# A change to a kernel

A Trainium2 kernel in raw Bass. Each change is traced through the code before it is run; then its result is given, and at the end why.

## The inputs

From the reference program:

~~~python
kernel_name = 'mk_cond_resid_d4_seqx_r2_c4d35f'
~~~

The reference program's inputs, by name, type and shape:

~~~text
x: float32 [16, 512, 512]
cond_1024: float32 [16, 512]
L0_cond_W1: float32 [512, 512]
L0_cond_b1: float32 [512]
L0_cond_W2: float32 [512, 512]
L0_cond_b2: float32 [512]
L1_cond_Wx: float32 [512, 512]
L1_cond_Wh: float32 [512, 512]
L1_cond_b: float32 [512]
L2_cond_W_f: float32 [512, 512]
L2_cond_b_f: float32 [512]
L2_cond_W_i: float32 [512, 512]
L2_cond_b_i: float32 [512]
L2_cond_W_h: float32 [512, 512]
L2_cond_b_h: float32 [512]
L3_cond_base_layer: float32 [512, 512]
L3_cond_w1: float32 [512, 512]
L3_cond_b1: float32 [512]
L3_cond_w2: float32 [512, 8192]
L3_cond_b2: float32 [8192]
L3_cond_ln_g: float32 [512]
L3_cond_ln_b: float32 [512]
~~~

## The kernel

This version passes the check below. Parts that the changes do not touch are left out, as marked.

~~~python
from contextlib import ExitStack
import concourse.bass as bass
from concourse import mybir
P = 128
B, T, D = 16, 512, 512
C = D // P
TS = 32
NBLK = T // TS
TOK = B * TS
RANK = 8
PADB = 32
EPS2 = 1e-8
# ... lines 13 to 19 left out
QUOTA = 6
# ... lines 21 to 23 left out
LAST_GROUPS = [("f", 0), ("i", 0), ("c", 0), ("f", 1), ("i", 1), ("c", 1), ("f", 2), ("i", 2), ("f", 3), ("i", 3), ("c", 2), ("c", 3)]
# ... lines 25 to 49 left out
def build(nc, x, cond, W1, b1, W2, b2, Wx, Wh, bx, Wf, bf, Wi, bi, Wc, bc, base, w1, c1, w2, c2, ln_g, ln_b, out):
    with ExitStack() as keep:
        def sb(name, shape, dt=F32):
            return keep.enter_context(nc.sbuf_tensor(name, shape, dt))
        ident = sb("ident", [P, P])
        condT = sb("condT", [P, C, PADB])
        x2_d, g_d, n_d = (nc.dram_tensor(s, [B, P, C, T], F32, kind="Internal").ap() for s in ("x2_d", "g_d", "n_d"))
        xa_d = nc.dram_tensor("xa_d", [RANK, B, D], F32, kind="Internal").ap()
        xb_d = nc.dram_tensor("xb_d", [B, 2 * RANK, D], F32, kind="Internal").ap()
        xnat = sb("xnat", [P, C, D])
        xnew = sb("xnew", [P, C, TOK])
        xt0 = sb("xt0", [P, C, TOK])
        xw = [sb(f"xw{q}", [P, TS, C, B]) for q in range(2)]
        hbuf = sb("hbuf", [P, TS, C, B])
        wx_hi, wx_lo = sb("wx_hi", [P, C, D], F32R), sb("wx_lo", [P, C, D], F32R)
# ... lines 65 to 73 stand in the diff
def by_chunk(steps):
    return steps[:].rearrange("p t c b -> p (t c b)").rearrange("p (c d) -> p c d", c=C)
def recurrence(nc, v):
# ... lines 77 to 82 stand in the diff
            return ctx.enter_context(nc.sbuf_tensor(name, shape, dt))
        def ps(name, shape):
            return ctx.enter_context(nc.psum_tensor(name, shape, F32))
        def sem(name):
            return ctx.enter_context(nc.semaphore(name))
        split = {k: (sb(f"{k}_hi", [P, C, D], F32R), sb(f"{k}_lo", [P, C, D], F32R)) for k in "fic"}
        split["x"] = v["wx_hi"], v["wx_lo"]
        wh_hi, wh_lo = (b[:].bitcast(F16).rearrange("p e (f d) -> p (e f) d", d=D) for b in (Sb, Pb))
        whs = sb("whs", [P, 4])
        sbx = sb("sbx", [P, C])
# ... lines 93 to 95 left out
        xt = [v["xt0"], U0]
        with ExitStack() as late:
            g_last, n_last = (late.enter_context(nc.sbuf_tensor(s, [P, C, TOK], F32)) for s in ("g_last", "n_last"))
        x1hi, x1lo = sb("x1hi", [P, C, TOK], F32R), sb("x1lo", [P, C, TOK], F32R)
        with ExitStack() as early:
            stage = [early.enter_context(nc.sbuf_tensor(f"stage{e}", [P, C, D], F32)) for e in range(2)]
# ... lines 102 to 119 left out
        raw = {"1": by_chunk(hbuf), "2": by_chunk(xw[1]), "f": stage[0][:], "i": stage[1][:],
               "c": gates[:, 0:C]}
        wT1, wT2, wx, wh, w1h = xt[1][:], gn[:], xt[0][:], gates[:, 0:C], by_chunk(xw[1])
# ... lines 123 to 125 left out
        crow, cent, ae = sb("crow", [B, D]), sb("cent", [B, D]), sb("ae", [B, D])
        lng, lnb = sb("lng", [B, D]), sb("lnb", [B, D])
        row = sb("row", [1, 3, D])
        ones = sb("ones", [1, PADB])
        stat = sb("stat", [B, 4])
        aeT = sb("aeT", [P, C, PADB])
        sg, hg, zs = (sb(s, [P, P]) for s in ("sg", "hg", "zs"))
        hT, hgT = sb("hT", [P, C, PADB]), sb("hgT", [P, C, PADB])
        (d_cond, d_w1, d_w2, d_wx, d_wh, d_f, d_i, d_c, d_rows, d_ln, d_h1, d_bias, d_c2) = (
            sem("p_" + s) for s in "d_cond d_w1 d_w2 d_wx d_wh d_f d_i d_c d_rows d_ln d_h1 d_bias d_c2".split())
        d_ring, d_lr = [sem(f"p_d_ring{e}") for e in range(3)], [sem(f"p_d_lr{e}") for e in range(2)]
        (s_id, s_one, s_pad, s_cols, s_colsT, s_wt, s_w1T, s_w1Tv, s_w2T, s_w2Tv, s_z, s_zc, s_v, s_sg, s_turn, s_turned, s_ln, s_ae,
         s_mx, s_amx, s_wh, s_wxh, s_wxl, s_wt3, s_w3h, s_w3l, s_hyp, s_lr) = (
# ... lines 139 to 147 stand in the diff
         s_gs, s_r, s_fr, s_in, s_g, s_n, s_h0) = (
            sem("r_" + s) for s in ("s_tr s_x1 s_x1h s_x1l s_mv s_xp s_xw s_rec s_pre0 s_pre s_h s_hs s_x2 s_x2h s_x2l s_f s_i s_c s_fs s_is "
                                    "s_gs s_r s_fr s_in s_g s_n s_h0").split())
        UP = C
        def cnt(j, per, pos):
            i, q = j
            return i * (2 * per) + (q * per + pos)
        def nxt(j):
            return (j[0], 1) if j[1] == 0 else (j[0] + 1, 0)
        def prv(j):
            return (j[0], 0) if j[1] == 1 else (j[0] - 1, 1)
        FIRST, LAST = (0, 0), (NBLK // 2 - 1, 1)
        def first(j, n=0):
            return isinstance(j[0], int) and 2 * j[0] + j[1] == n
        block = ctx.enter_context(nc.Block())
        @block.sync
        def _(sp):
            def load_x(t0):
                for a in range(C):
                    sp.dma_start(xnat[:, a, :], x[a * P // TS:(a + 1) * P // TS, bass.ds(t0, TS), :]).then_inc(d_x, 16)
            def spill(dst, src, b, m, done):
                sp.dma_start(dst[:, :, m, bass.ds(b[0] * (2 * TS) + b[1] * TS, TS)].rearrange("b p t -> p b t"),
                             src.rearrange("p (b t) -> p b t", t=TS)).then_inc(done, 16)
            def spill_x2(b):
                sp.wait_ge(s_x2, cnt(b, C, C))
                for m in range(C):
                    spill(x2_d, xt[b[1]][:, m, :], b, m, d_x2)
            def spill_gn(b, m):
                sp.wait_ge(s_g, cnt(b, C, UP + m + 1))
                spill(g_d, gst[:, m % 2, :], b, m, d_g[m % 2])
                sp.wait_ge(s_n, cnt(b, C, UP + m + 1))
                spill(n_d, nst[:, m % 2, :], b, m, d_n[m % 2])
# ... lines 180 to 189 left out
            def weight(dst, src, done):
                sp.dma_start(dst, src.rearrange("(c p) d -> p c d", p=P)).then_inc(done, 16)
            def as_row(src):
                return src.rearrange("(a d) -> a d", a=1)
            def unit(u):
# ... lines 195 to 199 left out
                sp.dma_start(ring[u % 3], v["w2"][k * P:(k + 1) * P, g * C * D:(g + 1) * C * D]).then_inc(d_ring[u % 3], 16)
            def factors_out(g):
                sp.wait_ge(s_lr, g + 1)
                for e in range(C):
                    src, d0 = lr[g % 2][e * PADB:e * PADB + B], (g % 2 * C + e) * (D // RANK)
                    if g < 2:
                        sp.dma_start(xa_d[:, :, d0:d0 + D // RANK].rearrange("r b d -> b r d"), src).then_inc(d_lr[g % 2], 16)
                    else:
                        for copy in range(2):
                            sp.dma_start(xb_d[:, copy * RANK:(copy + 1) * RANK, d0:d0 + D // RANK], src).then_inc(d_lr[g % 2], 16)
            sp.dma_start(crow[:], v["cond"]).then_inc(d_cond, 16)
            weight(raw["1"], v["W1"], d_w1)
            weight(raw["2"], v["W2"], d_w2)
            for n, k in enumerate(("b1", "b2", "c1")):
                sp.dma_start(row[:, n, :], as_row(v[k])).then_inc(d_rows, 16)
            weight(wx, v["Wx"], d_wx)
            for dst, k in ((lng, "ln_g"), (lnb, "ln_b")):
                sp.dma_start(dst[:], as_row(v[k]).to_broadcast([B, D])).then_inc(d_ln, 16)
            load_x(0)
            weight(wh, v["Wh"], d_wh)
            sp.dma_start(sbx[:], v["bx"].rearrange("(c p) -> p c", p=P), allow_slow_non_contiguous=True).then_inc(d_bias, 16)
            sp.wait_ge(s_wt, 2 * C)
            weight(w1h, v["w1"], d_h1)
            weight(raw["f"], v["Wf"], d_f)
            weight(raw["i"], v["Wi"], d_i)
            sp.wait_ge(s_tr, C)
            load_x(TS)
            sp.wait_ge(s_wh, 8)
            sp.wait_ge(s_z, 3)
            weight(raw["c"], v["Wc"], d_c)
            for k, w in (("f", "bf"), ("i", "bi"), ("c", "bc")):
                sp.dma_start(bias[k][:], v[w].rearrange("(c p) -> p c", p=P), allow_slow_non_contiguous=True).then_inc(d_bias, 16)
            for g in range(C):
                for e in range(C):
                    q = g * C + e
                    sp.dma_start(c2s[e * PADB:(e + 1) * PADB, g, :],
                                 as_row(v["c2"][q * D:(q + 1) * D]).to_broadcast([PADB, D])).then_inc(d_c2, 16)
            sp.wait_ge(s_tr, C * 2)
            load_x(2 * TS)
# ... lines 239 to 242 left out
            sp.wait_ge(s_tr, C * 3)
            load_x(3 * TS)
            factors_out(C - 1)
            spill_x2(FIRST)
            with sp.Fori(0, NBLK // 2 - 2) as i:
                for j, ahead in (((i, 1), 4), ((i + 1, 0), 5)):
                    middle(j, i * (2 * TS) + ahead * TS)
                    head(nxt(j))
            i = NBLK // 2 - 2
            middle((i, 1), 0)
# ... lines 253 to 272 stand in the diff
                sp.wait_ge(s_n, cnt(LAST, C, UP + m + 1))
                spill(n_d, n_last[:, m, :], LAST, m, d_last)
            sp.wait_ge(d_x, 16 * C * (NBLK + 1))
            for e in range(2):
                sp.wait_ge(d_lr[e], 16 * C * 3)
            sp.wait_ge(d_bias, 64)
        @block.tensor
        def _(pe):
            def transpose(p, m, a):
                if m == 0 and a == 0:
                    pe.wait_ge(d_x, cnt(p, 16 * C, 16 * C))
                if a == 0 and (m >= 2 or not first(p)):
                    pe.wait_ge(s_x1, cnt(p, C, m - 1))
                done = nc.tensor.transpose(trb[m % 2][:, a * P:(a + 1) * P], xnat[:, a, m * P:(m + 1) * P], ident[:])
                if a == C - 1:
                    done.then_inc(s_tr, 1)
            def step(j, t):
                pe.wait_ge(s_hs, cnt(j, TS, t + 1))
# ... lines 291 to 319 left out
            def group_mms(kind, m):
                hi, lo = split[kind]
                ahi, alo = (x1hi, x1lo) if kind == "x" else (x2hi, x2lo)
                return [(w[:, k, m * P:(m + 1) * P], a[:, k, :]) for k in range(C) for w, a in ((hi, ahi), (lo, ahi), (hi, alo))]
            def group_part(n, lo, hi, p, b):
                kind, m = GROUPS[n]
                if lo == 0:
                    if kind == "x":
                        pe.wait_ge(s_x1h, cnt(p, C, C))
                        pe.wait_ge(s_x1l, cnt(p, C, C))
                    else:
                        pe.wait_ge(s_x2h, cnt(b, C, C))
                        pe.wait_ge(s_x2l, cnt(b, C, C))
# ... lines 333 to 335 left out
                if hi == GM:
                    last.then_inc({"x": s_xp, "f": s_f, "i": s_i, "c": s_c}[kind], 1)
# ... lines 338 to 346 left out
            def factor_piece(u):
# ... lines 348 to 355 left out
                for e in range(C):
                    last = nc.tensor.matmul(lrp[g][e * PADB:(e + 1) * PADB, :], hgT[:, k, :], ring[u % 3][:, e * D:(e + 1) * D],
                                            start=(k == 0), stop=(k == C - 1), tile_position=(0, e * PADB))
                last.then_inc(s_hyp, 1)
            def first_block():
                at = 0
                for t in range(TS):
                    step(FIRST, t)
                    if t == 1:
                        pe.wait_ge(s_sg, 3)
                        nc.tensor.transpose(z, hg[:], ident[:]).then_inc(s_turn, 1)
# ... lines 367 to 373 left out
                    if t >= X_STEP and at < C * GM:
                        n, begin = at // GM, at % GM
# ... lines 376 to 381 left out
            def steps(j, lo, hi, l2=True, prep=True):
                b = prv(j) if not first(j) else None
                for t in range(lo, hi):
# ... lines 385 to 387 left out
                    at, end = t * QUOTA, (t + 1) * QUOTA
# ... lines 389 to 402 left out
            def turn_weight(src, c, dst, done):
                for r in range(C):
                    last = nc.tensor.transpose(dst[:, r * P:(r + 1) * P], src[:, r, c * P:(c + 1) * P], ident[:])
                last.then_inc(done, 1)
# ... lines 407 to 477 left out
            for n, (kind, m) in enumerate(LAST_GROUPS):
# ... lines 479 to 483 left out
                for e in range(2 * C):
                    if n == 0 and e % 2 == 0:
                        pe.wait_ge(s_x2h, cnt(LAST, C, e // 2 + 1))
                    nc.tensor.matmul(bank[n % 4][:], split[kind][e % 2][:, e // 2, m * P:(m + 1) * P], x2hi[:, e // 2, :], start=(e == 0), stop=False)
                if n == 0:
                    pe.wait_ge(s_x2l, cnt(LAST, C, C // 2))
# ... lines 490 to 494 left out
        def _(act):
# ... lines 496 to 498 left out
            def tanh(j, t):
                act.wait_ge(s_pre, cnt(j, TS, t + 1))
# ... lines 501 to 503 left out
                nc.scalar.activation(hbuf[:, t], pre[:], ACT.Tanh, scale=unscale).then_inc(s_h, 1)
            def x1_high(p, m):
                act.wait_ge(s_x1, cnt(p, C, m + 1))
                if not first(p):
                    act.wait_ge(s_xp, cnt(prv(p), C, C))
                nc.scalar.copy(x1hi[:, m, :], xnew[:, m, :]).then_inc(s_x1h, 1)
            def move(p, m):
                if not first(p) and not first(p, 1):
                    act.wait_ge(d_x2, cnt(p, 16 * C, -16 * C))
                    act.wait_ge(s_x2l, cnt(p, C, -C))
                act.wait_ge(s_x1, cnt(p, C, m + 1))
                nc.scalar.copy(xt[p[1]][:, m, :], xnew[:, m, :]).then_inc(s_mv, 1)
            def x2_high(b, m):
                act.wait_ge(s_x2, cnt(b, C, C))
                act.wait_ge(s_c, cnt(b, C, C))
                nc.scalar.copy(x2hi[:, m, :], xt[b[1]][:, m, :]).then_inc(s_x2h, 1)
            def input_products(p, m):
                act.wait_ge(s_xp, cnt(p, C, m + 1))
                nc.scalar.activation(xw[p[1]][:, :, m, :].rearrange("p t b -> p b t"), bank[m][:].rearrange("p (b t) -> p b t", t=TS),
                                     ACT.Identity, bias=sbx[:, m:m + 1], scale=whs[:, 2:3]).then_inc(s_xw, 1)
            def gate(b, kind, m, n=None):
                n = GROUPS.index((kind, m)) if n is None else n
                made, done, buf = (s_f, s_fs, fbuf) if kind == "f" else (s_i, s_is, ibuf)
                act.wait_ge(made, cnt(b, C, m + 1))
                act.wait_ge(s_g if kind == "f" else s_n, cnt(b, C, UP + m - 1))
                nc.scalar.activation(buf[:, m % 2, :], bank[n % 4][:], ACT.Sigmoid, bias=bias[kind][:, m:m + 1]).then_inc(done, 1)
            def forget_share(b, m):
                act.wait_ge(s_fr, cnt(b, C, UP + m + 1))
                if first(b, NBLK - 1):
                    dst = g_last[:, m, :]
                else:
                    act.wait_ge(d_g[m % 2], cnt(b, 16 * C // 2, 16 * (m // 2) + 16))
                    dst = gst[:, m % 2, :]
                nc.scalar.activation(dst, fbuf[:, m % 2, :], ACT.Copy, bias=EPS2).then_inc(s_g, 1)
            def weight_high(n):
                act.wait_ge(s_wt3, n + 1)
                nc.scalar.copy(split["fic"[n // C]][0][:, n % C, :], bank[n % 4][:]).then_inc(s_w3h, 1)
            def first_block():
                for t in range(TS):
# ... lines 543 to 577 left out
            for c in (0, 2):
                act.wait_ge(s_wt, c + 1)
                nc.scalar.copy(wT1[:, c, :], bank[c][:]).then_inc(s_w1T, 1)
            act.wait_ge(s_z, 1)
            nc.scalar.activation(sg[:], z, ACT.Sigmoid).then_inc(s_sg, 1)
            for c in (0, 2):
                act.wait_ge(s_wt, C + c + 1)
                nc.scalar.copy(wT2[:, c, :], bank[c][:]).then_inc(s_w2T, 1)
            act.wait_ge(d_wx, 16)
            for c in range(C):
                nc.scalar.copy(split["x"][0][:, c, :], wx[:, c, :]).then_inc(s_wxh, 1)
# ... lines 589 to 606 left out
            steps((0, 1), 0, HEAD, l2=False)
            with act.Fori(0, NBLK // 2 - 1) as i:
                sigmoid_table()
                for j in ((i, 1), (i + 1, 0)):
                    steps(j, HEAD, TS)
                    steps(nxt(j), 0, HEAD)
            sigmoid_table()
            steps(LAST, HEAD, TS, prep=False)
            for m in range(C):
                x2_high(LAST, m)
# ... lines 617 to 641 stand in the diff
                pool.wait_ge(s_x1h, cnt(p, C, m + 1))
                nc.gpsimd.tensor_tensor(x1lo[:, m, :], xnew[:, m, :], x1hi[:, m, :].bitcast(F32), ALU.subtract).then_inc(s_x1l, 1)
            def x2_low(b, m):
                pool.wait_ge(s_x2h, cnt(b, C, m + 1))
                nc.gpsimd.tensor_tensor(x2lo[:, m, :], xt[b[1]][:, m, :], x2hi[:, m, :].bitcast(F32), ALU.subtract).then_inc(s_x2l, 1)
            def add_h(j, s):
                pool.wait_ge(s_h, cnt(j, 2 * TS, 2 * STAGE * (s + 1)))
                if s == 0:
                    pool.wait_ge(s_mv, cnt(j, C, C))
                xs = xt[j[1]][:].rearrange("p c (b t) -> p c b t", t=TS)[:, :, :, s * STAGE:(s + 1) * STAGE]
                nc.gpsimd.tensor_tensor(xs, xs, hbuf[:, s * STAGE:(s + 1) * STAGE].rearrange("p t c b -> p c b t"), ALU.add).then_inc(s_x2, 1)
            def shares(b, m):
                pool.wait_ge(s_r, cnt(b, C * PIECES, PIECES * (m + 1)))
                nc.gpsimd.tensor_tensor(ibuf[:, m % 2, :], ibuf[:, m % 2, :], rbuf[:, m % 2, :], ALU.mult).then_inc(s_in, 1)
                forget_part(b, m)
            def forget_part(b, m):
                pool.wait_ge(s_r, cnt(b, C * PIECES, PIECES * (m + 1)))
                nc.gpsimd.tensor_tensor(fbuf[:, m % 2, :], fbuf[:, m % 2, :], rbuf[:, m % 2, :], ALU.mult).then_inc(s_fr, 1)
# ... lines 660 to 686 left out
            nc.gpsimd.memset(ident[:], 0.0).then_inc(s_id, 1)
            nc.gpsimd.memset(ones[:], 1.0).then_inc(s_one, 1)
            pool.wait_ge(s_id, 1)
            nc.gpsimd.affine_select(out=ident[:], in_=ident[:], compare_op=ALU.not_equal, fill=1.0, base=0,
                                    pattern=[[-1, P]], channel_multiplier=1).then_inc(s_id, 1)
            for c in range(C):
                pool.wait_ge(s_wxh, c + 1)
                nc.gpsimd.tensor_tensor(split["x"][1][:, c, :], wx[:, c, :], split["x"][0][:, c, :].bitcast(F32), ALU.subtract).then_inc(s_wxl, 1)
# ... lines 695 to 702 left out
            with pool.Fori(0, NBLK // 2 - 1) as i:
# ... lines 704 to 706 left out
            middle(LAST, prep=False)
            for m in range(C // 2):
                x2_low(LAST, m)
            shares(prv(LAST), C - 1)
            def first_u(m):
                if m == 0:
                    pool.wait_ge(d_x2, 16 * C * NBLK)
                    pool.wait_ge(s_x2h, C * NBLK)
                    pool.wait_ge(s_lowd, C // 2)
                    pool.wait_ge(s_xc, 1)
                pool.wait_ge(s_nc, m + 1)
                pool.wait_ge(s_bS, m + 1)
                nc.gpsimd.tensor_tensor(U0[:, m, :], nin[0][:, m, :], Sb[:, m % 2, :], ALU.mult).then_inc(s_bu, 1)
            def first_x(m):
# ... lines 721 to 734 stand in the diff
                first_x(m)
            pool.wait_ge(d_last, 16 * 2 * C)
        @block.vector
        def _(dve):
            def x1_gated(p, m):
                dve.wait_ge(s_tr, cnt(p, C, m + 1))
                if not first(p):
                    dve.wait_ge(s_mv, cnt(prv(p), C, m + 1))
                    dve.wait_ge(s_x1l, cnt(prv(p), C, C if first(p, 1) else m + 1))
                nc.vector.tensor_tensor(xnew[:, m, :].rearrange("p (b t) -> p b t", t=TS), trb[m % 2][:].rearrange("p (b t) -> p b t", t=TS),
                                        gate2[:, m, :].unsqueeze(2).to_broadcast([P, B, TS]), ALU.mult).then_inc(s_x1, 1)
            def gate_sum(b, m):
# ... lines 747 to 750 left out
                nc.vector.scalar_tensor_tensor(rbuf[:, m % 2, :], fbuf[:, m % 2, :], EPS2, ibuf[:, m % 2, :], ALU.add, ALU.add).then_inc(s_gs, 1)
# ... lines 752 to 756 left out
            def new_info(b, m, n=None):
                n = GROUPS.index(("c", m)) if n is None else n
                dve.wait_ge(s_c, cnt(b, C, UP + m + 1))
                dve.wait_ge(s_in, cnt(b, C, UP + m + 1))
                if first(b, NBLK - 1):
                    dst = n_last[:, m, :]
                else:
                    dve.wait_ge(d_n[m % 2], cnt(b, 16 * C // 2, 16 * (m // 2) + 16))
                    dst = nst[:, m % 2, :]
                nc.vector.scalar_tensor_tensor(dst, bank[n % 4][:], bias["c"][:, m:m + 1], ibuf[:, m % 2, :],
                                               ALU.add, ALU.mult).then_inc(s_n, 1)
            def work(j, t, item, l2, prep):
# ... lines 769 to 772 left out
                elif l2 and (t >= HEAD or not first(j)):
# ... lines 774 to 778 left out
                    else:
                        new_info(b, m)
            def weight_low(n):
                dve.wait_ge(s_w3h, n + 1)
                nc.vector.tensor_tensor(split["fic"[n // C]][1][:, n % C, :], bank[n % 4][:], split["fic"[n // C]][0][:, n % C, :].bitcast(F32),
                                        ALU.subtract).then_inc(s_w3l, 1)
            def factors(g):
                dve.wait_ge(s_hyp, C * (g + 1))
                dve.wait_ge(d_c2, 16 * C * C)
                if g >= 2:
                    dve.wait_ge(d_lr[g % 2], 16 * C)
                nc.vector.tensor_tensor(lr[g % 2], lrp[g][:].rearrange("p (d r) -> p r d", r=RANK),
                                        c2s[:, g, :].rearrange("p (d r) -> p r d", r=RANK), ALU.add).then_inc(s_lr, 1)
            def first_work(item):
# ... lines 793 to 803 left out
                else:
                    for e in range(2):
                        dve.wait_ge(d_lr[e], 16 * C * 3)
            def steps(j, lo, hi, l2=True, prep=True, early=DVE_EARLY, late=DVE_LATE, work=work):
                for t in range(lo, hi):
                    if t == 0:
                        dve.wait_ge(s_xw, cnt(j, C, C))
                    dve.wait_ge(s_rec, cnt(j, TS, t + 1))
                    nc.vector.tensor_tensor(pre0[:], rec[:, :, 0, :], xw[j[1]][:, t], ALU.add).then_inc(s_pre0, 1)
                    dve.wait_ge(s_pre0, cnt(j, TS, t + 1))
                    nc.vector.tensor_tensor(pre[:], rec[:, :, 1, :], pre0[:], ALU.add).then_inc(s_pre, 1)
                    for item in early.get(t, []):
                        work(j, t, item, l2, prep)
                    dve.wait_ge(s_h, cnt(j, 2 * TS, 2 * t + 2))
                    nc.vector.tensor_tensor(hs[:, :, 1, :], hbuf[:, t], hs[:, :, 0, :], ALU.subtract).then_inc(s_hs, 1)
# ... lines 819 to 825 left out
            for n, s in enumerate((s_c, s_fs, s_is, s_fr, s_in, s_g, s_n)):
                nc.vector.memset(pre0[:, 0, n:n + 1], 0.0).then_inc(s, UP)
            for n, s in enumerate(d_g + d_n):
                nc.vector.memset(pre0[:, 1, n:n + 1], 0.0).then_inc(s, 16)
            dve.wait_ge(d_cond, 16)
            nc.vector.tensor_reduce(stat[:, 0:1], crow[:], axis=AX.X, op=ALU.add).then_inc(s_ln, 1)
            dve.wait_ge(s_ln, 1)
            nc.vector.scalar_tensor_tensor(cent[:], stat[:, 0:1].to_broadcast([B, D]), -1.0 / D, crow[:], ALU.mult, ALU.add).then_inc(s_ln, 1)
# ... lines 834 to 837 left out
            nc.vector.tensor_scalar(stat[:, 2:3], stat[:, 1:2], 1.0 / D, LN_EPS, ALU.mult, ALU.add).then_inc(s_ln, 1)
# ... lines 839 to 844 left out
            nc.vector.tensor_tensor(hg[:], z, sg[:], ALU.mult).then_inc(s_v, 1)
# ... lines 846 to 852 left out
            nc.vector.scalar_tensor_tensor(cent[:], cent[:], stat[:, 0:1], lng[:], ALU.mult, ALU.mult).then_inc(s_ln, 1)
            dve.wait_ge(s_ln, 7)
            nc.vector.tensor_tensor(ae[:], cent[:], lnb[:], ALU.add).then_inc(s_ae, 1)
            dve.wait_ge(s_turn, 2)
            by_batch = turned.rearrange("p (c b) -> p c b", c=C)[:, :, 0:B]
            nc.vector.tensor_scalar(gate2[:], by_batch, 2.0, None, ALU.add).then_inc(s_turned, 1)
# ... lines 859 to 865 left out
            for m in range(2, C):
                dve.wait_ge(s_x1h, m + 1)
                nc.vector.tensor_tensor(x1lo[:, m, :], xnew[:, m, :], x1hi[:, m, :].bitcast(F32), ALU.subtract).then_inc(s_x1l, 1)
# ... lines 869 to 873 left out
            nc.vector.tensor_scalar(whs[:, 3:4], whs[:, 0:1], 2.0 ** -14, None, ALU.mult).then_inc(s_wh, 1)
            nc.vector.tensor_scalar(whs[:, 1:2].bitcast(I32), whs[:, 0:1].bitcast(I32), -1, 254 << 23, ALU.mult, ALU.add).then_inc(s_wh, 1)
            dve.wait_ge(s_wh, 4)
            nc.vector.tensor_scalar(whs[:, 2:3], whs[:, 1:2], 2.0 ** 14, None, ALU.mult).then_inc(s_wh, 1)
            dve.wait_ge(s_wh, 5)
            nc.vector.tensor_scalar(wh_hi, wh, whs[:, 2:3], None, ALU.mult).then_inc(s_wh, 1)
            dve.wait_ge(s_wh, 6)
            nc.vector.scalar_tensor_tensor(wh_lo, wh, whs[:, 2:3], wh_hi, ALU.mult, ALU.subtract).then_inc(s_wh, 1)
# ... lines 882 to 884 left out
            nc.vector.tensor_scalar(sbx[:], sbx[:], whs[:, 2:3], None, ALU.mult).then_inc(s_wh, 1)
            dve.wait_ge(s_turn, 3)
            nc.vector.tensor_scalar(h0wh[:], by_batch, whs[:, 2:3], None, ALU.mult).then_inc(s_turned, 1)
            dve.wait_ge(s_xw, C)
            dve.wait_ge(s_turned, 3)
            nc.vector.tensor_tensor(xw[0][:, 0], xw[0][:, 0], h0wh[:], ALU.add).then_inc(s_h0, 1)
            dve.wait_ge(s_h0, 1)
            steps(FIRST, 0, TS, early=DVE_FIRST_EARLY, late=DVE_FIRST_LATE, work=lambda j, t, item, l2, prep: first_work(item))
            steps((0, 1), 0, HEAD, early={}, late=DVE_SECOND_LATE, work=lambda j, t, item, l2, prep: first_work(item))
            with dve.Fori(0, NBLK // 2 - 1) as i:
                for j in ((i, 1), (i + 1, 0)):
                    steps(j, HEAD, TS)
                    steps(nxt(j), 0, HEAD)
            steps(LAST, HEAD, TS, prep=False)
            for m in range(C // 2, C):
                dve.wait_ge(s_x2h, cnt(LAST, C, m + 1))
                nc.vector.tensor_tensor(x2lo[:, m, :], xt[1][:, m, :], x2hi[:, m, :].bitcast(F32), ALU.subtract).then_inc(s_lowd, 1)
            for t in range(HEAD):
                for item in DVE_EARLY.get(t, []) + DVE_LATE.get(t, []):
# ... lines 904 to 915 stand in the diff
                    dve.wait_ge(s_bu, m - 1)
                nc.vector.tensor_tensor_scan(Sb[:, m % 2, ::-1], gin[0][:, m, ::-1], zero, 1.0, ALU.mult, ALU.add).then_inc(s_bS, 1)
                if m >= 2:
                    dve.wait_ge(s_bx, m - 1)
                nc.vector.tensor_tensor_scan(Pb[:, m % 2, :], gin[0][:, m, :], zero, condT[:, m, 0:1], ALU.mult, ALU.add).then_inc(s_bP, 1)
            def first_sum(m):
                dve.wait_ge(s_bu, m + 1)
                nc.vector.tensor_tensor_scan(U0[:, m, :], one, U0[:, m, :], 0.0, ALU.mult, ALU.add).then_inc(s_bH, 1)
# ... lines 924 to 959 stand in the diff
    x2_d, g_d, n_d, xa_d, xb_d, d_x2, d_last = (v[k] for k in "x2_d g_d n_d xa_d xb_d d_x2 d_last".split())
    with ExitStack() as ctx:
        def sb(name, shape, dt=F32):
            return ctx.enter_context(nc.sbuf_tensor(name, shape, dt))
        def ps(name, shape):
            return ctx.enter_context(nc.psum_tensor(name, shape, F32))
        def sem(name):
            return ctx.enter_context(nc.semaphore(name))
        NT = T // P
        PAIR = 2 * RANK
        GRP = 32
        YR = 2 * GRP + PAIR
        LOW_BY_DVE = 2
        U = [U0, sb("U1", [P, C, T])]
# ... lines 974 to 980 stand in the diff
        xbs = [sb(f"xbs{q}", [YR, D], F32R) for q in range(2)]
        ys = [sb(f"ys{q}", [YR, T], F32R) for q in range(2)]
        oout = sb("oout", [P, NT, D])
        start = sb("start", [P, 32])
# ... lines 985 to 991 stand in the diff
         s_yp, s_yh, s_yl, s_op, s_o) = (
            sem("t_" + s) for s in ("s_zero s_xat s_xah s_xal s_xag s_P s_S s_u s_xp s_H s_x3 s_x3h s_lowd s_lowp s_xbh s_xbl "
                                    "s_yp s_yh s_yl s_op s_o").split())
        def cnt(b, per, pos):
            i, q = b
            return i * (2 * per) + (q * per + pos)
        def nxt(b):
            return (b[0], 1) if b[1] == 0 else (b[0] + 1, 0)
        def number(b):
            return b[0] * 2 + b[1]
        def grp(tile, g, n=PAIR):
            return tile[g * GRP:g * GRP + n, :]
        block = ctx.enter_context(nc.Block())
        @block.sync
        def _(sp):
            streams = ((gin, g_d, d_g), (nin, n_d, d_n), (xin, x2_d, d_x))
            def load(q, b):
                for dst, src, done in streams:
                    sp.dma_start(dst[q], src[bass.ds(b, 1)].rearrange("a p c t -> (a p) c t")).then_inc(done[q], 16)
            def load_factor(q, b):
                for g in range(3):
                    sp.dma_start(grp(xbr[q], g), xb_d[bass.ds(b, 1), :, :].rearrange("a r d -> (a r) d")).then_inc(d_xb[q], 16)
            def load_ahead(b):
                sp.wait_ge(s_P, cnt(b, C, C))
                sp.wait_ge(s_S, cnt(b, C, C))
                sp.wait_ge(s_u, cnt(b, C, C))
                sp.wait_ge(s_xp, cnt(b, C, C))
                load(b[1], number(b) + 2)
                sp.wait_ge(s_xbl, cnt(b, 1, 1))
                load_factor(b[1], number(b) + 2)
            def store(b):
# ... lines 1023 to 1029 stand in the diff
            load_factor(0, 0)
            load_factor(1, 1)
            sp.wait_ge(d_last, 16 * 2 * C)
            load_ahead((0, 0))
            with sp.Fori(0, B // 2 - 2) as i:
                for q in range(2):
                    load_ahead(nxt((i, q)))
                    store((i, q))
            load_ahead((B // 2 - 2, 1))
            for q in range(2):
                store((B // 2 - 2, q))
            for q in range(2):
                store((B // 2 - 1, q))
            for t in range(NT):
                sp.wait_ge(d_out[t], 16 * (B + 1))
        @block.vector
        def _(dve):
            def scans(b, m):
                q = b[1]
                if m == 0:
                    dve.wait_ge(d_g[q], b[0] * 16 + 16)
                dve.wait_ge(s_u, cnt(b, C, m - 1))
                nc.vector.tensor_tensor_scan(Sb[:, m % 2, ::-1], gin[q][:, m, ::-1], zero, 1.0, ALU.mult, ALU.add).then_inc(s_S, 1)
                dve.wait_ge(s_xp, cnt(b, C, m - 1))
                nc.vector.tensor_tensor_scan(Pb[:, m % 2, :], gin[q][:, m, :], zero, condT[:, m, bass.ds(number(b), 1)],
                                             ALU.mult, ALU.add).then_inc(s_P, 1)
            def sum_u(b, m):
                dve.wait_ge(s_u, cnt(b, C, m + 1))
                nc.vector.tensor_tensor_scan(U[b[1]][:, m, :], one, U[b[1]][:, m, :], 0.0, ALU.mult, ALU.add).then_inc(s_H, 1)
            def add_sum(b, m):
                dve.wait_ge(s_xp, cnt(b, C, m + 1))
                dve.wait_ge(s_H, cnt(b, C, m + 1))
                nc.vector.tensor_tensor(X[b[1]][:, m, :], X[b[1]][:, m, :], U[b[1]][:, m, :], ALU.add).then_inc(s_x3, 1)
            def x3_low(b, m):
                dve.wait_ge(s_x3h, cnt(b, C, m + 1))
                nc.vector.tensor_tensor(x3lo[b[1]][:, m, :], X[b[1]][:, m, :], x3hi[b[1]][:, m, :].bitcast(F32), ALU.subtract).then_inc(s_lowd, 1)
            def factor_low(b):
                dve.wait_ge(s_xbh, cnt(b, 1, 1))
                nc.vector.tensor_tensor(grp(xbs[b[1]], 1), grp(xbr[b[1]], 1), grp(xbs[b[1]], 1).bitcast(F32), ALU.subtract).then_inc(s_xbl, 1)
            def y_low(b):
                dve.wait_ge(s_yh, cnt(b, 1, 1))
                nc.vector.tensor_tensor(grp(ys[b[1]], 2), grp(yp[b[1]], 2), grp(ys[b[1]], 2).bitcast(F32), ALU.subtract).then_inc(s_yl, 1)
            def body(b, ahead=True, behind=None):
                for m in range(C):
                    if ahead:
                        scans(nxt(b), m)
                    sum_u(b, m)
                    if m == 1 and behind:
                        y_low(behind)
                    if m == C - 1:
                        factor_low(b)
# ... lines 1081 to 1087 stand in the diff
                x3_low((0, 0), m)
            dve.wait_ge(s_xah, 1)
            nc.vector.tensor_tensor(xa[:, :, :, RANK:PAIR], xat[:].rearrange("p c r b -> p c b r"),
                                    xa[:, :, :, 0:RANK].bitcast(F32), ALU.subtract).then_inc(s_xal, 1)
            factor_low((0, 0))
            for m in range(C):
                scans((0, 1), m)
            with dve.Fori(0, B // 2 - 1) as i:
                body((i, 1), True, (i, 0))
                body((i + 1, 0), True, (i, 1))
            body((B // 2 - 1, 1), False, (B // 2 - 1, 0))
            y_low((B // 2 - 1, 1))
        @block.gpsimd
        def _(pool):
            def times_n(b, m):
                q = b[1]
                if m == 0:
                    pool.wait_ge(d_n[q], b[0] * 16 + 16)
                pool.wait_ge(s_S, cnt(b, C, m + 1))
                nc.gpsimd.tensor_tensor(U[q][:, m, :], nin[q][:, m, :], Sb[:, m % 2, :], ALU.mult).then_inc(s_u, 1)
            def add_P(b, m):
                q = b[1]
                if m == 0:
                    pool.wait_ge(d_x[q], b[0] * 16 + 16)
                pool.wait_ge(s_P, cnt(b, C, m + 1))
                nc.gpsimd.tensor_tensor(X[q][:, m, :], xin[q][:, m, :], Pb[:, m % 2, :], ALU.add).then_inc(s_xp, 1)
            def x3_low(b, m):
                pool.wait_ge(s_x3h, cnt(b, C, m + 1))
                nc.gpsimd.tensor_tensor(x3lo[b[1]][:, m, :], X[b[1]][:, m, :], x3hi[b[1]][:, m, :].bitcast(F32), ALU.subtract).then_inc(s_lowp, 1)
            def body(b, ahead=True, before=None):
                if before:
                    pool.wait_ge(s_x3, cnt(before, C, C))
# ... lines 1120 to 1139 left out
        def _(act):
            def free(b):
                act.wait_ge(s_op, cnt(b, NT, NT))
            def x3_high(b, m):
                act.wait_ge(s_x3, cnt(b, C, m + 1))
                nc.scalar.copy(x3hi[b[1]][:, m, :], X[b[1]][:, m, :]).then_inc(s_x3h, 1)
            def factor_high(b):
                act.wait_ge(d_xb[b[1]], b[0] * 48 + 48)
                nc.scalar.copy(xbs[b[1]][:], xbr[b[1]][:]).then_inc(s_xbh, 1)
            def factor_groups(b):
                nc.scalar.copy(xag[b[1]][:].rearrange("p c (g r) -> p c g r", r=GRP)[:, :, :, 0:PAIR],
                               xa[:, :, bass.ds(number(b), 1), :].to_broadcast([P, C, 3, PAIR])).then_inc(s_xag, 1)
            def y_high(b):
                act.wait_ge(s_yp, cnt(b, 1, 1))
                nc.scalar.copy(ys[b[1]][:], yp[b[1]][0:YR, :]).then_inc(s_yh, 1)
            def put_out(b, t):
                act.wait_ge(s_op, cnt(b, NT, 2 * NT + t + 1))
                act.wait_ge(d_out[t], number(b) * 16 + 16)
                nc.scalar.copy(oout[:, t, :], outp[t][:]).then_inc(s_o, 1)
# ... lines 1159 to 1171 left out
            nc.scalar.copy(xa[:, :, :, 0:RANK], xat[:].rearrange("p c r b -> p c b r")).then_inc(s_xah, 1)
# ... lines 1173 to 1181 left out
            for t in range(NT):
                put_out((B // 2 - 1, 1), t)
        @block.tensor
        def _(pe):
            def product(b, t):
                q = b[1]
                pe.wait_ge(s_o, cnt(b, NT, t + 1))
                tok = slice(t * P, (t + 1) * P)
                for m in range(C):
                    for e, (a, w) in enumerate(((x3hi[q], bhi), (x3lo[q], bhi), (x3hi[q], blo))):
                        nc.tensor.matmul(outp[t][:], a[:, m, tok], w[:, m, :], start=(m == 0 and e == 0), stop=False)
            def low_rank(b, t):
                q = b[1]
                nc.tensor.matmul(outp[t][:], ys[q][:, t * P:(t + 1) * P], xbs[q][:], start=False, stop=True).then_inc(s_op, 1)
            pe.wait_ge(d_xa, 16)
# ... lines 1197 to 1239 left out
~~~

## The check

Each version is built for the chip and then run in the instruction-level simulator with its race detector on. The run must end, and the outputs must be finite and agree with the reference within bounds. A version can fail by a data race, a semaphore race, a deadlock, NaN or inf, wrong values, a read of memory that it has not written, or a refusal by the build. The simulator fills memory that was never written with NaN and refuses most reads of bytes that still belong to an earlier tile.

## Change 1, to the kernel above

~~~diff
--- before.py
+++ after.py
@@ -65,9 +65,10 @@
         U0, X0 = sb("U0", [P, C, T]), sb("X0", [P, C, T])
         Sb, Pb = sb("Sb", [P, 2, T]), sb("Pb", [P, 2, T])
         const = sb("const", [P, 2])
-        gin, nin, xin, braw = [xnew[:], by_chunk(xw[0])], [by_chunk(hbuf), by_chunk(xw[1])], [xt0[:], xnat[:]], xnat[:]
+        xar = sb("xar", [P, D])
+        gin, nin, xin, braw = [xnew[:], by_chunk(hbuf)], [by_chunk(xw[0]), by_chunk(xw[1])], [xt0[:], xnat[:]], xnat[:]
         bhi, blo = wx_hi, wx_lo
-        d_x2, d_last = (keep.enter_context(nc.semaphore(s)) for s in ("d_x2", "d_last"))
+        d_x2, d_last, d_xa = (keep.enter_context(nc.semaphore(s)) for s in ("d_x2", "d_last", "d_xa"))
         one, zero = (const[:, e:e + 1].to_broadcast([P, T]) for e in range(2))
         recurrence(nc, locals())
         tail(nc, locals())
@@ -77,6 +78,7 @@
     x, ident, condT = v["x"], v["ident"], v["condT"]
     x2_d, g_d, n_d, xa_d, xb_d = (v[k] for k in "x2_d g_d n_d xa_d xb_d".split())
     xnat, xnew, xw, hbuf, gin, nin, xin, braw, bhi, blo = (v[k] for k in "xnat xnew xw hbuf gin nin xin braw bhi blo".split())
+    xar, d_xa = v["xar"], v["d_xa"]
     U0, X0, Sb, Pb, const, one, zero = (v[k] for k in "U0 X0 Sb Pb const one zero".split())
     with ExitStack() as ctx:
         def sb(name, shape, dt=F32):
@@ -139,9 +141,9 @@
             sem("p_" + s) for s in ("s_id s_one s_pad s_cols s_colsT s_wt s_w1T s_w1Tv s_w2T s_w2Tv s_z s_zc s_v s_sg s_turn s_turned s_ln s_ae "
                                     "s_mx s_amx s_wh s_wxh s_wxl s_wt3 s_w3h s_w3l s_hyp s_lr").split())
         d_x2, d_last = v["d_x2"], v["d_last"]
-        d_early0 = [sem(f"r_d_early{n}") for n in range(3)]
+        d_early0, d_early = ([sem(f"r_d_early{b}{n}") for n in range(3)] for b in range(2))
         s_gc, s_nc, s_xc, s_bS, s_bP, s_bu, s_bx, s_bH = (sem("r_" + s) for s in "s_gc s_nc s_xc s_bS s_bP s_bu s_bx s_bH".split())
-        d_x, d_early, d_base = (sem("r_" + s) for s in "d_x d_early d_base".split())
+        d_x, d_base = (sem("r_" + s) for s in "d_x d_base".split())
         s_b2, s_bh, s_lowd = (sem("r_" + s) for s in "s_b2 s_bh s_lowd".split())
         d_g, d_n = ([sem(f"r_d_{s}{e}") for e in range(2)] for s in "gn")
         (s_tr, s_x1, s_x1h, s_x1l, s_mv, s_xp, s_xw, s_rec, s_pre0, s_pre, s_h, s_hs, s_x2, s_x2h, s_x2l, s_f, s_i, s_c, s_fs, s_is,
@@ -253,20 +255,29 @@
             head((i + 1, 0))
             middle((i + 1, 0), None)
             head(LAST)
+            done2, done1 = T - 2 * TS, T - TS
+            sp.wait_ge(s_x1l, C * (NBLK + 1))
+            sp.wait_ge(d_x2, 16 * C * (NBLK - 1))
+            sp.wait_ge(s_x2l, C * (NBLK - 1))
+            for e in range(2):
+                sp.wait_ge(d_g[e], 16 * (C // 2 * (NBLK - 2) + 1))
+                sp.wait_ge(d_n[e], 16 * (C // 2 * (NBLK - 2) + 1))
+                sp.wait_ge(d_lr[e], 16 * C * (e + 1))
+            for n, (dst, src, end) in enumerate(((gin, g_d, done2), (nin, n_d, done2), (xin, x2_d, done1))):
+                sp.dma_start(dst[0][:, :, 0:end], src[0, :, :, 0:end]).then_inc(d_early0[n], 16)
+            weight(braw, v["base"], d_base)
+            sp.dma_start(xar[:], xa_d.rearrange("r b d -> (r b) d")).then_inc(d_xa, 16)
             middle(LAST, None)
-            sp.wait_ge(d_x2, 16 * C * (NBLK - 1))
             spill_x2(LAST)
             for m in range(2, C):
                 spill_gn(prv(LAST), m)
             for e in range(2):
                 sp.wait_ge(d_g[e], 16 * (C // 2 * (NBLK - 1) + 1))
                 sp.wait_ge(d_n[e], 16 * (C // 2 * (NBLK - 1) + 1))
-            early = T - TS
-            for n, (dst, src) in enumerate(((gin, g_d), (nin, n_d), (xin, x2_d))):
-                sp.dma_start(dst[0][:, :, 0:early], src[0, :, :, 0:early]).then_inc(d_early0[n], 16)
-            weight(braw, v["base"], d_base)
-            for dst, src in ((gin, g_d), (nin, n_d)):
-                sp.dma_start(dst[1][:, :, 0:early], src[1, :, :, 0:early]).then_inc(d_early, 16)
+            for n, (dst, src) in enumerate(((gin, g_d), (nin, n_d))):
+                sp.dma_start(dst[0][:, :, done2:done1], src[0, :, :, done2:done1]).then_inc(d_early0[n], 16)
+            for n, (dst, src) in enumerate(((gin, g_d), (nin, n_d))):
+                sp.dma_start(dst[1][:, :, 0:done1], src[1, :, :, 0:done1]).then_inc(d_early[n], 16)
             for m in range(C):
                 sp.wait_ge(s_g, cnt(LAST, C, UP + m + 1))
                 spill(g_d, g_last[:, m, :], LAST, m, d_last)
@@ -617,25 +628,22 @@
             forget_share(prv(LAST), C - 1)
             def last_cols(m):
                 act.wait_ge(s_g, UP + C * (NBLK - 1) + m + 1)
-                for b in range(2):
-                    done = nc.scalar.copy(gin[b][:, m, T - TS:], g_last[:, m, b * TS:(b + 1) * TS])
-                done.then_inc(s_gc, 1)
+                nc.scalar.copy(gin[0][:, m, T - TS:], g_last[:, m, 0:TS]).then_inc(s_gc, 1)
+            for c in range(C):
+                act.wait_ge(s_b2, c + 1)
+                nc.scalar.copy(bhi[:, c, :], braw[:, c, :]).then_inc(s_bh, 1)
             for kind, m in LAST_GROUPS[:-2]:
                 if kind != "c":
                     gate(LAST, kind, m, LAST_GROUPS.index((kind, m)))
                 if kind == "i" and m:
                     forget_share(LAST, m - 1)
-                if (kind, m) == ("i", 2):
-                    act.wait_ge(d_early0[0], 16)
-                    act.wait_ge(d_early, 32)
-                    last_cols(0)
-                    last_cols(1)
-                    for c in range(C):
-                        act.wait_ge(s_b2, c + 1)
-                        nc.scalar.copy(bhi[:, c, :], braw[:, c, :]).then_inc(s_bh, 1)
-            last_cols(2)
+                    if m == 1:
+                        act.wait_ge(d_early0[0], 32)
+                    last_cols(m - 1)
             forget_share(LAST, C - 1)
-            last_cols(3)
+            last_cols(C - 1)
+            act.wait_ge(d_early[0], 16)
+            nc.scalar.copy(gin[1][:, :, T - TS:], g_last[:, :, TS:2 * TS])
         @block.gpsimd
         def _(pool):
             def x1_low(p, m):
@@ -721,14 +729,15 @@
                 pool.wait_ge(s_xc, 1)
                 pool.wait_ge(s_bP, m + 1)
                 nc.gpsimd.tensor_tensor(X0[:, m, :], xin[0][:, m, :], Pb[:, m % 2, :], ALU.add).then_inc(s_bx, 1)
+            pool.wait_ge(d_early0[2], 16)
+            nc.gpsimd.tensor_copy(xin[0][:, :, T - TS:], xt[1][:, :, 0:TS]).then_inc(s_xc, 1)
             shares(LAST, 0)
             shares(LAST, 1)
-            pool.wait_ge(d_early0[2], 16)
-            nc.gpsimd.tensor_copy(xin[0][:, :, T - TS:], xt[1][:, :, 0:TS]).then_inc(s_xc, 1)
+            first_u(0)
+            first_x(0)
             shares(LAST, 2)
-            for m in range(2):
-                first_u(m)
-                first_x(m)
+            first_u(1)
+            first_x(1)
             forget_part(LAST, C - 1)
             for m in range(2, C):
                 first_u(m)
@@ -904,12 +913,9 @@
                     work(nxt(LAST), t, item, True, False)
             def last_cols(m):
                 if m == 0:
-                    dve.wait_ge(d_early0[1], 16)
-                    dve.wait_ge(d_early, 32)
+                    dve.wait_ge(d_early0[1], 32)
                 dve.wait_ge(s_n, UP + C * (NBLK - 1) + m + 1)
-                for b in range(2):
-                    done = nc.vector.tensor_copy(nin[b][:, m, T - TS:], n_last[:, m, b * TS:(b + 1) * TS])
-                done.then_inc(s_nc, 1)
+                nc.vector.tensor_copy(nin[0][:, m, T - TS:], n_last[:, m, 0:TS]).then_inc(s_nc, 1)
             def first_scans(m):
                 dve.wait_ge(s_gc, m + 1)
                 if m >= 2:
@@ -924,36 +930,39 @@
                 dve.wait_ge(s_bx, m + 1)
                 dve.wait_ge(s_bH, m + 1)
                 nc.vector.tensor_tensor(X0[:, m, :], X0[:, m, :], U0[:, m, :], ALU.add)
-            for m in range(C):
+            dve.wait_ge(d_base, 16)
+            for c in range(C):
+                at = slice(c * P, (c + 1) * P)
+                nc.vector.scalar_tensor_tensor(braw[:, c, at], ident[:], 2.0, braw[:, c, at], ALU.mult, ALU.add).then_inc(s_b2, 1)
+            def shares_of(m):
                 gate_sum(LAST, m)
                 recip(LAST, m, 0, PIECES)
-                if m < 2:
-                    new_info(LAST, m, LAST_GROUPS.index(("c", m)))
-                if m == 1:
-                    dve.wait_ge(d_base, 16)
-                    for c in range(C):
-                        at = slice(c * P, (c + 1) * P)
-                        nc.vector.scalar_tensor_tensor(braw[:, c, at], ident[:], 2.0, braw[:, c, at], ALU.mult, ALU.add).then_inc(s_b2, 1)
-                if m == 2:
-                    last_cols(0)
-                    last_cols(1)
-                    first_scans(0)
-                    first_scans(1)
-            new_info(LAST, 2, LAST_GROUPS.index(("c", 2)))
+            def info(m):
+                new_info(LAST, m, LAST_GROUPS.index(("c", m)))
+                last_cols(m)
+            shares_of(0)
+            for c in range(C):
+                dve.wait_ge(s_bh, c + 1)
+                nc.vector.tensor_tensor(blo[:, c, :], braw[:, c, :], bhi[:, c, :].bitcast(F32), ALU.subtract)
+            info(0)
+            shares_of(1)
+            info(1)
+            first_scans(0)
+            shares_of(2)
+            first_scans(1)
+            first_sum(0)
+            shares_of(3)
             dve.wait_ge(s_r, C * PIECES * NBLK)
             nc.vector.tensor_tensor(ibuf[:, 1, :], ibuf[:, 1, :], rbuf[:, 1, :], ALU.mult).then_inc(s_in, 1)
-            new_info(LAST, 3, LAST_GROUPS.index(("c", 3)))
-            last_cols(2)
-            last_cols(3)
+            info(2)
             first_scans(2)
-            first_sum(0)
             first_sum(1)
+            info(3)
             first_scans(3)
-            dve.wait_ge(s_bh, C)
+            dve.wait_ge(d_early[1], 16)
+            nc.vector.tensor_copy(nin[1][:, :, T - TS:], n_last[:, :, TS:2 * TS])
             first_sum(2)
             first_sum(3)
-            for c in range(C):
-                nc.vector.tensor_tensor(blo[:, c, :], braw[:, c, :], bhi[:, c, :].bitcast(F32), ALU.subtract)
 def tail(nc, v):
     condT, out, ident = v["condT"], v["out"], v["ident"]
     gin, nin, xin, bhi, blo, U0, X0, Sb, Pb, one, zero = (v[k] for k in "gin nin xin bhi blo U0 X0 Sb Pb one zero".split())
@@ -974,7 +983,6 @@
         X = [X0, sb("X1", [P, C, T])]
         x3hi = [sb(f"x3hi{q}", [P, C, T], F32R) for q in range(2)]
         x3lo = [sb(f"x3lo{q}", [P, C, T], F32R) for q in range(2)]
-        xar = sb("xar", [P, D])
         xa = sb("xa", [P, C, B, PAIR], F32R)
         xag = [sb(f"xag{q}", [P, C, 3 * GRP], F32R) for q in range(2)]
         xbr = [sb(f"xbr{q}", [YR, D]) for q in range(2)]
@@ -985,7 +993,7 @@
         yp = [ps(f"yp{q}", [P, T]) for q in range(2)]
         outp = [ps(f"outp{i}", [P, D]) for i in range(NT)]
         xat = ps("xat", [P, C, RANK, B])
-        d_xa = sem("t_d_xa")
+        xar, d_xa = v["xar"], v["d_xa"]
         d_g, d_n, d_x, d_xb = ([sem(f"t_d_{s}{q}") for q in range(2)] for s in ("g", "n", "x", "xb"))
         d_out = [sem(f"t_d_out{t}") for t in range(NT)]
         (s_zero, s_xat, s_xah, s_xal, s_xag, s_P, s_S, s_u, s_xp, s_H, s_x3, s_x3h, s_lowd, s_lowp, s_xbh, s_xbl,
@@ -1023,7 +1031,6 @@
                 for t in range(NT):
                     sp.wait_ge(s_o, cnt(b, NT, NT + t + 1))
                     sp.dma_start(out[bass.ds(number(b), 1), t * P:(t + 1) * P, :].rearrange("a p d -> (a p) d"), oout[:, t, :]).then_inc(d_out[t], 16)
-            sp.dma_start(xar[:], xa_d.rearrange("r b d -> (r b) d")).then_inc(d_xa, 16)
             sp.wait_ge(d_x2, 16 * C * NBLK)
             sp.dma_start(xin[1], x2_d[1]).then_inc(d_x[1], 16)
             sp.wait_ge(s_zero, 2)
@@ -1081,7 +1088,7 @@
                     add_sum(b, m)
                     if 0 < m <= LOW_BY_DVE:
                         x3_low(b, m - 1)
-            ups = [(s, 16) for s in d_out + d_g + d_n + d_x[:1]] + [(s, C) for s in (s_S, s_P, s_u, s_xp, s_H, s_x3)] + [(s_o, NT), (s_op, 2 * NT)]
+            ups = [(s, C) for s in (s_x3, s_S, s_P, s_u, s_xp, s_H)] + [(s_o, NT), (s_op, 2 * NT)] + [(s, 16) for s in d_out + d_g + d_n + d_x[:1]]
             for n, (s, up) in enumerate(ups):
                 nc.vector.memset(start[:, n:n + 1], 0.0).then_inc(s, up)
             for m in range(LOW_BY_DVE):
~~~

### Trace

1. Hunks in order.
 - Names: `gin[1]` becomes hbuf, `nin[0]` becomes xw[0]; `xar` and `d_xa` move to the outer scope.
 - Semaphores: `d_early` becomes two.
 - Sync queue: first loads of `gin[0]`, `nin[0]` (columns 0:448), `xin[0]` (0:480), base and xar now precede `middle(LAST)`. Columns 448:480 and `gin[1]`/`nin[1]` come later.
 - ACT: bhi copies move ahead of the last gates; `last_cols` runs per m; one copy fills `gin[1]`.
 - Pool: the `xin[0]` tail copy comes first; `first_u(0)`/`first_x(0)` stand before `shares(LAST, 2)`.
 - DVE: the last phase is reordered, and `info(2)` moves behind the DVE's own ibuf multiply.
 - Tail: xar allocation and load removed, `ups` reordered.

2. Early spill counts. 448 columns are blocks 0..13. `d_g[e]` starts at 16 and gains 32 per block, so 16*(2*14+1) = 464 means 14 blocks landed. For x2, 16*4*15 = 960 means 15 blocks, and 15*32 = 480 columns. The counts match the slices. `head` and `middle` bodies are left out. The printed finish (`spill_x2(LAST)`, then `spill_gn(prv(LAST), 2..3)`) fits a head that spills exactly what these waits need.

3. Is xnew free for `gin[0]`, and xnat free for base? `wait_ge(s_x1l, C * (NBLK + 1))` is 68, one block past the last. The 17 loads implied by `wait_ge(d_x, 16 * C * (NBLK + 1))` show a dummy block 16, so 68 is plausible. An x1l of block 16 follows its x1, which follows its transposes out of xnat. Whether a `move` of block 16 into xt0 runs in the head of LAST is decided in omitted lines and stays open.

4. Is xw[0] free for `nin[0]`? Its last printed use is `xw[j[1]][:, t]` in block 14. `d_x2` at 960 requires that block's spill, hence s_x2 for 14, hence its last tanh, which follows the last DVE read. hbuf is busy through LAST, and its load comes only after `spill_x2(LAST)`, so the swap serves a purpose and closes on s_x2.

5. `d_lr[1] >= 128` looks wrong at first: g=1 gives 64, g=3 gives 128, total 192, so 128 could be met by part of g=3. However, DVE waits for 192 on both in `first_work`, early in the run, and the s_x1l wait of 68 comes after DVE work later than that. Every increment has happened, xa_d is complete, and the xar read is ordered.

6. Two DMAs on one semaphore: `d_early0[0]` and `d_early0[1]` are waited at 32, the full total; `d_early0[2]` and each `d_early[n]` have one DMA and are waited at 16. No partial total is used. The Trainium skill's DMA page warns of in-flight DMAs sharing a semaphore; waiting for the complete sum avoids that.

7. Base: DVE waits `d_base`, updates braw and raises s_b2 to 4. ACT then copies bhi, raising s_bh. DVE waits s_bh per chunk before blo. The old PE readers of wx_hi are past, since `x2_high(LAST)` waited s_c at 64, all of block 14's c groups. ACT's bhi copies need only s_b2, and DVE reaches that before needing any LAST gate, so there is no cycle.

8. Pool's tail copy reads xt[1]. `x2_low(LAST, m)` waited s_x2h, whose ACT copy waited the full s_x2, so the adds are ordered. `first_u(0)` keeps its waits `d_x2`, `s_x2h`, `s_lowd`, `s_xc` before U0 is overwritten. That closes.

9. Deadlock walk of the end phase. DVE: shares_of 0, info 0, shares_of 1, info 1, first_scans(0) (needs s_gc 1). ACT gives s_gc 1 after gate i1 and `forget_share(LAST, 0)`, fed by pool `shares(LAST, 0)`. Pool: shares 0, 1, then `first_u(0)` needs s_nc 1 and s_bS 1, both from DVE before shares_of(2). s_gc 2 needs s_fr of shares 1, available. shares_of(3) needs gates f3 and i3; gate i3 wants s_n >= 60+4+2 = 66, given by info(1). These printed waits progress.

10. s_in by hand. It starts at UP = 4. Blocks 0..14 add 60, giving 64. Pool shares(LAST, 0) and (1) make 66. `new_info(LAST, 2)` waits `cnt(b, C, UP + m + 1)` = 60+4+3 = 67, meant for pool's `shares(LAST, 2)` on `ibuf[:, 0, :]`. Who else increments s_in? DVE: `tensor_tensor(ibuf[:, 1, :], ..., rbuf[:, 1, :], ALU.mult).then_inc(s_in, 1)`, the m = 3 product.

11. Before the change, `new_info(LAST, 2, ...)` stood ahead of that multiply, so only pool could take s_in from 66 to 67. Now the order is `shares_of(3)`, wait s_r, DVE multiply with its increment, then `info(2)`. If DVE is first, its own increment makes 67. `info(2)` then passes while pool may not have multiplied `ibuf[:, 0, :]`. Only the wait of 68 in `info(3)` covers both.

12. Does another wait order pool's shares 2 before the DVE multiply? `first_scans(1)` needs s_gc 2, hence shares 1. `first_sum(0)` needs s_bu 1, from `first_u(0)`, which pool issues before shares 2. `s_r` counts DVE's own reciprocals. Gates f3 and i3 come before `forget_share(LAST, 2)` on ACT, so s_fs and s_is of m = 3 do not imply s_fr of m = 2. `gate_sum`'s own waits are left out; rbuf slot 1 for m = 3 needs reuse protection from m = 1 only, and no printed fact points to m = 2. Pool shares 2 has additionally been pushed behind `first_u(0)` and `first_x(0)`, both 512-column operations.

13. Does timing hide it? After s_bS 1 and s_bP 1, DVE still runs shares_of(2), two scans, a sum and shares_of(3), so pool may well finish first and the values may be right. Nothing orders it, though: 67 is reachable by either the pool or the DVE increment.

14. Remaining places. xar is [P, D], 2 KiB per partition, moved out to span both phases; no total can be formed. The `ups` reorder keeps every amount. PE waits on bank reuse are left out, and the LAST_GROUPS order is unchanged. `gin[1]` and `nin[1]` tails wait `d_early[0]` and `d_early[1]` at 16, after DMA into the same tiles.

15. Weighing: the block-16 `move` is undecided by print. The s_in ambiguity follows from printed lines and does not depend on the schedule for a detector of unordered increments. An unordered read of `ibuf[:, 0, :]` is its consequence, but the wait at 67 is the earlier event. The forecast is a semaphore race on s_in.

Verdict before the run: it fails with a semaphore race (chance of passing: 9 in 100).

### Result

The version failed with a semaphore race.

~~~text
SemaphoreRace: DVE (I-9136) waits for semaphore $195 r_s_in >= 67, which can be met by Pool (I-7526) (incremented it to 67) and also by DVE (I-9133) (incremented it to 68): on hardware the wait may pass after either.
~~~

## Trying a fix

Steps 10 and 11 found it: I-9136 is the `info(2)` wait for 67, Pool's I-7526 is `shares(LAST, 2)`, and DVE's I-9133 is the m = 3 multiply. `info(2)` must precede that multiply. The 128 on `d_lr[1]` likewise leaves parallel g = 3 increments uncounted; 192 counts all.

~~~diff
--- before.py
+++ after.py
@@ -263,5 +263,5 @@
                 sp.wait_ge(d_g[e], 16 * (C // 2 * (NBLK - 2) + 1))
                 sp.wait_ge(d_n[e], 16 * (C // 2 * (NBLK - 2) + 1))
-                sp.wait_ge(d_lr[e], 16 * C * (e + 1))
+                sp.wait_ge(d_lr[e], 16 * C * 3)
             for n, (dst, src, end) in enumerate(((gin, g_d, done2), (nin, n_d, done2), (xin, x2_d, done1))):
                 sp.dma_start(dst[0][:, :, 0:end], src[0, :, :, 0:end]).then_inc(d_early0[n], 16)
@@ -953,7 +953,7 @@
             first_sum(0)
             shares_of(3)
+            info(2)
             dve.wait_ge(s_r, C * PIECES * NBLK)
             nc.vector.tensor_tensor(ibuf[:, 1, :], ibuf[:, 1, :], rbuf[:, 1, :], ALU.mult).then_inc(s_in, 1)
-            info(2)
             first_scans(2)
             first_sum(1)
~~~

With `info(2)` first, only Pool can raise `s_in` to 67, and the DVE increment is ordered after the wait. Pool reaches `shares(LAST, 2)` after `first_u(0)` and `first_x(0)`, whose inputs DVE has already issued, so no cycle appears. Both `d_lr` semaphores total 192, which DVE awaited long before. The main remaining risk is a fault in left-out lines, such as a late `move` into `xt0` against the early load. Chance of passing: 82 in 100.

The patched version passed the check.

The pass confirms that the order of `info(2)` and the m = 3 product was the fault; the patched version was not run on a chip. The patch cures it, at the price that DVE's m = 3 product now stands behind `info(2)`. The `d_lr` edit is not proven: no run tested it alone, and by step 5 all 192 had landed before that wait, so "likewise" overstates it.

## Why change 1 failed

The rule is the message's: a wait that different increments can meet is refused. It is the detector's rule for increments of one semaphore by engines that nothing else orders, and no printed wait orders Pool's third product before DVE's. In the kernel before the change, `new_info(LAST, 2, ...)` stood ahead of the same multiply, so DVE's increment followed the wait.

A chip is exposed too (not run): the engines share no order but semaphores, so `info(2)` could read `ibuf[:, 0, :]` before Pool's multiply lands and write a wrong `n_last[:, 2, :]`. How often DVE would win is unknown.

The trace in hindsight. Steps 10 and 11 decided it; 67, 66 and 64 recount correctly. Step 6 also holds: `d_early0[2]` and each `d_early[n]` have one DMA and are waited at 16, and `d_early0[0]` and `[1]` total 32. Step 4 goes too far where it closes the hbuf swap on s_x2 alone: s_x2 covers Pool's reads of hbuf, but DVE also reads `hbuf[:, t]` for `hs`. The `s_n` waits in `spill_gn(prv(LAST), m)`, which stand before the load of `gin[1]`, are what could cover the last of those reads. That gap had no part in the failure. Step 1 miscounts a name: the new `d_early` is a list of three semaphores, of which the change uses two; this too had no part in the failure.

Step 3 left the `move` of block 16 open on omitted lines, and step 2 inferred the body of `head`; step 12 rested partly on the unprinted waits of `gate_sum`. The result shows that nothing left out ordered the pair. The patched version keeps the early loads, so the check found no fault in what steps 2 and 3 left open.

To carry over. When a change reorders an engine's own increment of a semaphore that another engine also increments, recount each wait on that semaphore. An increment that could meet the wait in place of one that it counts must be ordered after the wait, or after the increments that it counts, unless, as in step 5, other waits already order them all before that wait.
